# A change to a kernel

A Trainium2 kernel in raw Bass. Each change is traced through the code before it is run; then its result is given, and at the end why.

## The inputs

The reference program's inputs, by name, type and shape:

~~~text
x: float32 [8, 512, 256]
ctx_1024: float32 [8, 512, 256]
mask_BxSxS2_if1: int32 [8, 512, 512]
L0_ffn_gate_w: float32 [8, 256]
L0_ffn_gate_up_proj: float32 [8, 2048, 256]
L0_ffn_down_proj: float32 [8, 256, 1024]
L1_xattn_Wq: float32 [256, 256]
L1_xattn_bq: float32 [256]
L1_xattn_Wk: float32 [256, 256]
L1_xattn_bk: float32 [256]
L1_xattn_Wv: float32 [256, 256]
L1_xattn_bv: float32 [256]
L1_xattn_Wo: float32 [256, 256]
L1_xattn_bo: float32 [256]
L1_ffn_Wq: float32 [256, 512]
L1_ffn_Wkv: float32 [256, 1024]
L1_ffn_Ws: float32 [256, 8]
L1_ffn_Wo: float32 [8, 64, 256]
L1_ffn_bo: float32 [8, 256]
~~~

## The kernel

This version passes the check below. Parts that the changes do not touch are left out, as marked.

~~~python
from contextlib import ExitStack
import concourse.bass as bass
from concourse import mybir
ALU = mybir.AluOpType
ACT = mybir.ActivationFunctionType
AX = mybir.AxisListType
F32 = mybir.dt.float32
BF16 = mybir.dt.bfloat16
F32R = mybir.dt.float32r
I32 = mybir.dt.int32
U32 = mybir.dt.uint32
P = 128
B, S, D = 8, 512, 256
KC = D // P
TB = S // P
NT = B * TB
E, F = 8, 1024
FC = F // P
TOPK = 2
XT = 2 * P
MAXT = NT * TOPK * P // XT + E - 1
CAP = NT * P + XT
EPS = 1e-5
HEADS, DK = 16, 16
G, HG = 4, 4
SH, SDK, STOP = 8, 64, 3
# ... lines 27 to 30 left out
    def sb(self, name, shape, dt=F32):
        return self.ctx.enter_context(self.nc.sbuf_tensor(f"{self.tag}_{name}", shape, dt))
    def ps(self, name, shape, dt=F32):
        return self.ctx.enter_context(self.nc.psum_tensor(f"{self.tag}_{name}", shape, dt))
    def sem(self, name):
        self.sems.append(self.ctx.enter_context(self.nc.semaphore(f"{self.tag}_{name}")))
        return self.sems[-1]
def constants(nc, ident, before, ones, iota8):
    with ExitStack() as ctx:
        m = Names(nc, ctx, "const")
        filled, done = m.sem("filled"), m.sem("done")
        block = ctx.enter_context(nc.Block())
        @block.gpsimd
        def _(pool):
            pool.memset(ident[:, :], 0.0).then_inc(filled, 1)
            pool.memset(before[:, :], 0.0).then_inc(filled, 1)
            pool.memset(ones[:, :], 1.0).then_inc(done, 1)
            for e in range(E):
                pool.memset(iota8[:, e:e + 1], float(e)).then_inc(done, 1)
            pool.wait_ge(filled, 2)
            pool.affine_select(out=ident[:, :], in_=ident[:, :], compare_op=ALU.not_equal, fill=1.0,
                               base=0, pattern=[[-1, P]], channel_multiplier=1).then_inc(done, 1)
            pool.affine_select(out=before[:, :], in_=before[:, :], compare_op=ALU.is_ge, fill=1.0,
                               base=0, pattern=[[-1, P]], channel_multiplier=1).then_inc(done, 1)
            pool.wait_ge(done, E + 3)
# ... lines 56 to 63 left out
def feature_attention(nc, io, x_in, ctxT_in, x, stats, ident, k_d, v_d):
    with ExitStack() as ctx:
# ... lines 66 to 79 left out
        at = m.sb("at", [P, 2, KC, S])
# ... lines 81 to 107 left out
        def _(sp):
# ... lines 109 to 111 left out
            for w, name in ((wk, "wkT"), (wv, "wvT")):
                sp.dma_start(w[:, :, :], io[name].rearrange("(c p) n -> p c n", p=P)).then_inc(kv_w_in, 16)
            sp.dma_start(bk[:, :], io["bk"].rearrange("(c p) -> p c", p=P), allow_slow_non_contiguous=True).then_inc(kv_w_in, 16)
# ... lines 115 to 215 left out
        def _(dve):
# ... lines 217 to 230 left out
            def normalise(tile):
                for i in range(TB):
                    t = tile + i
                    dve.tensor_scalar(xn[:, i, :], x[:, bass.ds(t, 1), :], mv[:, bass.ds(t, 1), 0],
                                      rstd[:, bass.ds(t, 1)], ALU.subtract, ALU.mult).then_inc(xn_ready, 1)
# ... lines 236 to 259 left out
            def attend(b, par):
# ... lines 261 to 263 left out
                for c in range(KC):
                    dve.scalar_tensor_tensor(out=at[:, par, c, :], in0=ex[:, c, :], scalar=rsum[:, c:c + 1],
                                             in1=ctxT[:, c, bass.ds(b * S, S)], op0=ALU.mult, op1=ALU.mult).then_inc(at_ready, 1)
            def add(b, par):
                dve.wait_ge(att_ready, b + 1)
                dve.tensor_tensor(x[:, bass.ds(b * TB, TB), :], att[par][:, :, :], x[:, bass.ds(b * TB, TB), :], ALU.add).then_inc(x_added, 1)
                dve.wait_ge(x_added, b + 3)
                for i in range(TB):
                    dve.bn_stats(stats[:, bass.ds(b * TB + i, 1), :], x[:, bass.ds(b * TB + i, 1), :]).then_inc(st2_done, 1)
# ... lines 273 to 282 left out
def load_expert(queue, io, e, raw, w_in):
    queue.dma_start(raw[0][:, :, :], io["gateupT"][e].rearrange("(c p) f -> p c f", p=P)).then_inc(w_in, 16)
    queue.dma_start(raw[1][:, :, :], io["downT"][e].rearrange("(c p) d -> p c d", p=P)).then_inc(w_in, 16)
def split_expert(pool, e, raw, parts, ones, w_in, loads, heads_done, w_ready):
# ... lines 287 to 290 left out
    pool.wait_ge(w_in, 32 * loads)
# ... lines 292 to 299 left out
def route(nc, io, rows, outs, x, stats, ident, before, ones, iota8, xn, weight, place, tile_at, row_base, raw, parts, w_in, heads_done, w_ready):
    with ExitStack() as ctx:
# ... lines 302 to 341 left out
        step, piece_ready = m.sem("step"), m.sem("piece_ready")
# ... lines 343 to 349 left out
        def _(sp):
            sp.dma_start(gateT[:, :, :], io["gateT"].rearrange("(c p) e -> p c e", p=P)).then_inc(gate_in, 16)
            load_expert(sp, io, 0, raw, w_in)
            sp.wait_ge(zero_set, 1)
            sp.dma_start(outs[NT * TOPK * P:MAXT * XT, :].rearrange("(p r) d -> p r d", p=P),
                         zeros[:, 0:D].rearrange("p (a d) -> p a d", a=1).to_broadcast([P, MAXT * XT // P - NT * TOPK, D])).then_inc(spare_zeroed, 16)
# ... lines 356 to 358 left out
            for e in range(E):
                at = sp.value_load(pad_at[0:1, e:e + 1], min_val=0, max_val=(E - 1) * CAP + NT * P)
                sp.dma_start(rows[bass.ds(at, XT), :].rearrange("(p r) d -> p (r d)", p=P), zeros[:, :]).then_inc(padded, 16)
# ... lines 362 to 364 left out
        def _(pe):
# ... lines 366 to 373 left out
            def ranks(g):
# ... lines 375 to 383 left out
                pe.matmul(out[:, :, :], ones[:, :], cum[:, g:g + 1, :].to_broadcast([P, TB, E]), start=False, stop=True).then_inc(rank_ready, 1)
# ... lines 385 to 401 left out
        def _(act):
# ... lines 403 to 405 left out
            for t in range(NT):
# ... lines 407 to 410 left out
                if t >= 2 * TB and t % 2 == 0:
                    i = (t - 2 * TB) // 2
                    w, part = pieces[i]
                    if i == 0:
                        act.wait_ge(w_in, 32)
# ... lines 416 to 419 left out
        def _(pool):
# ... lines 421 to 427 left out
            pool.wait_ge(scattered, 16 * NT * TOPK)
        @block.vector
        def _(dve):
            n = [0]
            def then(ins):
                n[0] += 1
                ins.then_inc(step, 1)
                dve.wait_ge(step, n[0])
# ... lines 436 to 457 left out
            def count(g):
# ... lines 459 to 524 left out
def experts(nc, io, rows, outs, ident, ones, tile_at, row_base, bias, flag, raw, parts, w_in, w_more, heads_done, w_ready, done_sems):
    with ExitStack() as ctx:
# ... lines 527 to 555 left out
        def _(sp):
            for e in range(E):
                base = sp.value_load(row_base[0:1, e:e + 1], min_val=0, max_val=(E - 1) * CAP)
                with sp.Fori(bound(sp, e), bound(sp, e + 1)) as g:
                    sp.wait_ge(xtp_ready, g + 1)
                    sp.dma_start(xin[:, :, :], rows[bass.ds(sp.snap(g * XT + base), XT), :].rearrange("(h p) d -> p h d", p=P)).then_inc(x_in, 16)
# ... lines 562 to 573 left out
        def _(pe):
# ... lines 575 to 582 left out
            for e in range(E):
                pe.wait_ge(w_ready, e + 1)
                with pe.Fori(bound(pe, e), bound(pe, e + 1)) as g:
                    pe.wait_ge(xl_ready, g + 1)
                    for q in range(Q):
                        if q >= 2:
                            pe.wait_ge(h_ready, g * Q + (q - 1))
                        for w, out, done in ((0, gp[q % 2], g_ready), (F, up[q % 2], u_ready)):
# ... lines 591 to 598 left out
                            last.then_inc(done, 1)
# ... lines 600 to 616 left out
        def _(act):
# ... lines 618 to 621 left out
            act.dma_start(outs[0:P, 0:P], y[:, 0, 0:P]).then_inc(stored, 16)
# ... lines 623 to 626 left out
            tiles = bound(act, E)
            with act.Fori(0, tiles) as g:
                act.wait_ge(made_ready, g + 1)
                piece = (g % PIECES) * (2 * P)
                act.dma_start(raw_m[:, :, :], io["masks"][bass.ds(piece, 2 * P), :].rearrange("(h p) n -> p h n", p=P)).then_inc(raw_in, 16)
# ... lines 632 to 645 left out
                act.dma_start(outs[bass.ts(g, XT), :].rearrange("(h p) d -> p h d", p=P), y[:, :, :]).then_inc(stored, 16)
                act.wait_ge(made_ready, g + 2)
                act.dma_start(bias[bass.ds(piece, 2 * P), :].rearrange("(h p) n -> p h n", p=P), made[:, :, :]).then_inc(bias_stored, 16)
            act.wait_ge(stored, tiles * 16 + 16)
            act.wait_ge(bias_stored, tiles * 16 + 16)
            act.copy(y[:, 0, 0:1], ident[:, 0:1])
        @block.vector
        def _(dve):
# ... lines 654 to 678 left out
            tiles = bound(dve, E)
            dve.wait_ge(least_ready, tiles + 1)
# ... lines 681 to 683 left out
def cross_attention(nc, io, outs, x, weight, place, ident, ones, bias, flag, q_d, k_d, v_d, weights, w_in, s_weights, s_wo):
    with ExitStack() as ctx:
        m = Names(nc, ctx, "ca")
        HALF, RM = P // 2, 3 * DK
        wq, wo, bq, bv, bo = (weights[n] for n in ("wq", "wo", "bq", "bv", "bo"))
        ident16, tiny16 = m.sb("ident16", [P, P], BF16), m.sb("tiny16", [P, P], BF16)
# ... lines 690 to 696 stand in the diff
        nb, nbT = m.sb("nb", [P, 2, TB, S], BF16), m.sb("nbT", [P, 3, TB, S], BF16)
        rv = m.sb("rv", [P, S])
        qf = m.sb("qf", [P, KC, S])
        qp = m.sb("qp", [P, 2, KC, S], F32R)
        q_stack = [m.sb(f"q_stack{g}", [P, HG // 2, S], F32R) for g in range(G)]
        k_stack = [m.sb(f"k_stack{g}", [P, HG // 2, S], F32R) for g in range(G)]
        tick = m.sb("tick", [P, 1])
        s_raw = dict(zip(s_weights, [got[0][:, i * KC:(i + 1) * KC, :, :].rearrange("p t j d -> p t (j d)") for i in range(2)]
# ... lines 705 to 707 left out
        mfull, mrow = m.sb("mfull", [HG * TB, P]), m.sb("mrow", [HG * TB, 2, P], F32R)
        pr = m.sb("pr", [P, 2, HG, S])
        vw = m.sb("vw", [P, G, TB, HG, 32])
        avs, rec = m.sb("avs", [P, S]), m.sb("rec", [P, TB, HG])
        on = m.sb("on", [P, TB, D])
        outT = m.sb("outT", [P, KC, S])
        na = [m.ps(f"na{i}", [P, 2, S]) for i in range(2)]
        st = [m.ps(f"st{i}", [P, S]) for i in range(2)]
# ... lines 716 to 722 stand in the diff
        qp_ready = m.sem("qp_ready")
        q_head, q_stored, half_stored = m.sem("q_head"), m.sem("q_stored"), [m.sem(f"half_stored{c}") for c in range(KC)]
        vw_in = [m.sem(f"vw_in{g}") for g in range(G)]
        stack_in = [m.sem(f"stack_in{g}") for g in range(G)]
        na_full, max_done, st_full, exp_done = m.sem("na_full"), m.sem("max_done"), m.sem("st_full"), m.sem("exp_done")
        mh_ready, ml_ready, m_in = m.sem("mh_ready"), m.sem("ml_ready"), m.sem("m_in")
        av_done, av_free = m.sem("av_done"), m.sem("av_free")
        rec_ready, bo_added = m.sem("rec_ready"), m.sem("bo_added")
        misc_full, misc_free = m.sem("misc_full"), m.sem("misc_free")
# ... lines 732 to 745 stand in the diff
        def jobs_at(g, r):
            return [(n, j[0]) for n, j in enumerate(JOBS) if j[1:] == (g, r)]
        def number(name):
# ... lines 749 to 754 stand in the diff
                sp.dma_start(nb[:, par, :, :], bias[bass.ds(b * S, S), :].rearrange("(t p) n -> p t n", p=P)).then_inc(nb_in, 16)
            def load_bias_T(b, par):
                sp.dma_start(nbT[:, par, :, :], bias[bass.ds(b * S + B * S, S), :].rearrange("(t p) n -> p t n", p=P)).then_inc(nbT_in, 16)
            def store_half(c):
                sp.wait_ge(qp_ready, c + 1)
                sp.dma_start(q_d[0:2 * D, :].rearrange("(r c p) n -> p r c n", r=2, p=P)[:, :, c, :], qp[:, :, c, :].bitcast(F32)).then_inc(half_stored[c], 16)
            def store_q(b):
                sp.wait_ge(qp_ready, b * KC + KC)
                sp.dma_start(q_d[bass.ds(b * 2 * D, 2 * D), :].rearrange("(r c p) n -> p r c n", r=2, p=P),
                             qp[:, :, :, :].bitcast(F32)).then_inc(q_stored, 16)
            def rows_of(dram, b, r, j, g):
                return dram[bass.ds(b * 2 * D + r * D + g * HG * DK, HG * DK), :].rearrange("(i j d) n -> j d i n", j=2, d=DK)[j]
            def load_k(g, b):
                for j in range(2):
                    for r in range(3):
                        lo = j * HALF + r * DK
                        sp.dma_start(k_stack[g][lo:lo + DK, :, :].bitcast(F32), rows_of(k_d, b, r // 2, j, g)).then_inc(stack_in[g], 16)
                    lo = j * HALF + RM
                    sp.dma_start(q_stack[g][lo:lo + 2, :, :].bitcast(F32),
                                 zrow[:, :].rearrange("p (a n) -> p a n", a=1).to_broadcast([2, HG // 2, S])).then_inc(stack_in[g], 16)
            def load_q(g, b):
                for j in range(2):
                    for r in range(3):
                        lo = j * HALF + r * DK
                        sp.dma_start(q_stack[g][lo:lo + DK, :, :].bitcast(F32), rows_of(q_d, b, r % 2, j, g)).then_inc(stack_in[g], 16)
# ... lines 780 to 800 stand in the diff
            store_q(1)
            sp.wait_ge(added, 3 * TB)
            for n in s_weights:
                sp.dma_start(s_raw[n][:, :, :], io[n].rearrange("(c p) n -> p c n", p=P)).then_inc(sw_in, 16)
            sp.dma_start(s_wo[:, :, :], io["sWo"].rearrange("(c p) n -> p c n", p=P)).then_inc(sw_in, 16)
            with sp.Fori(0, B) as b:
# ... lines 807 to 809 left out
                load_bias((b + 1) % B, (b + 1) % 2)
                load_bias_T((b + 2) % B, (b + 2) % 3)
                for g in range(G):
# ... lines 813 to 816 left out
                    load_q(g, (b + 1) % B)
                    if g < G - 1:
                        sp.wait_ge(av_done, b * G * TB + (g * TB + 2 * TB))
# ... lines 820 to 826 stand in the diff
            sp.wait_ge(nbT_in, 16 * (B + 2))
            sp.wait_ge(m_in, 64 * (B * G + 1))
            sp.wait_ge(sw_in, 16 * 4)
        @block.tensor
        def _(pe):
# ... lines 832 to 834 left out
            def max_rows(n, a, par):
                bank_free(n)
                pe.wait_ge(max_done, a * RUNS + RUNS + 2)
                pe.transpose(misc[0:HG * TB, 0:P], negmax[:, par, :, :, :].rearrange("p j i t -> p (j i t)"), ident[:, :]).then_inc(misc_full, 1)
            def output(n, c):
                bank_free(n)
                for t in range(2):
                    tok = (2 * c + t) * P
                    for i in range(KC):
                        last = pe.matmul(misc[:, t * D:(t + 1) * D], outT[:, i, tok:tok + P], wo[:, i, :], start=(i == 0), stop=(i == KC - 1))
# ... lines 845 to 856 left out
            def prepare(n, name, b):
                bank_free(n)
                c = int(name[-1]) if name[-1].isdigit() else 0
                if name == "bo":
                    pe.wait_ge(bvb_ready, KC)
                    for i in range(KC):
                        last = pe.matmul(misc[:, 0:D], bvb[:, i, :], wo[:, i, :], start=(i == 0), stop=(i == KC - 1))
                elif name == "rv":
# ... lines 865 to 867 left out
                elif name[0] == "x":
# ... lines 869 to 871 left out
                else:
                    for i in range(KC):
                        last = pe.matmul(misc[:, :], wq[:, i, c * P:(c + 1) * P], xT[:, i, :], start=(i == 0), stop=(i == KC - 1))
                last.then_inc(misc_full, 1)
            def score_a(g, b, s, a, masked):
# ... lines 877 to 883 stand in the diff
                    pe.wait_ge(max_done, a * RUNS + r + 1)
                if masked:
                    pe.matmul(na[r % 2][:, i, :], ident16[:, :], nb[:, b % 2, t, :], start=True, stop=False)
                last = pe.matmul(na[r % 2][:, i, :], q_stack[g][rows, i, t * P:(t + 1) * P], k_stack[g][rows, i, :],
# ... lines 888 to 890 left out
            def score_b(g, b, s, u, masked):
                t, i, j = s // HG, s % 2, s // 2 % 2
                rows = slice(j * HALF, (j + 1) * HALF)
# ... lines 894 to 898 left out
                pe.matmul(st[i][:, :], k_stack[g][rows, i, t * P:(t + 1) * P], q_stack[g][rows, i, :],
                          start=not masked, stop=True).then_inc(st_full, 1)
            def values(g, t):
                for h in range(HG):
# ... lines 903 to 905 left out
            def all_units(masked):
                for g in range(2):
                    for r in range(RUNS):
                        for s in (2 * r, 2 * r + 1):
                            score_a(g, 0, s, g, masked)
                        for n, (name, b, spot) in enumerate(FIRST):
                            if spot == g * RUNS + r:
# ... lines 913 to 916 left out
                with pe.Fori(0, B) as b:
                    for g in range(G):
                        u = b * G + g
                        for r in range(RUNS):
# ... lines 921 to 927 left out
                            elif r % 2 == 0:
                                pe.wait_ge(exp_done, u * SLOTS + (HG * t + HG + 2))
# ... lines 930 to 933 left out
                            for n, name in jobs_at(g, r):
# ... lines 935 to 937 left out
                                elif name[0] == "n":
                                    queries(job, u)
                                elif name[0] == "t":
                                    features(job, int(name[1]))
                                elif name[0] == "o":
# ... lines 943 to 956 stand in the diff
            with pe.Else():
                all_units(False)
            pe.wait_ge(exp_done, B * G * SLOTS + 2)
            values(G - 1, TB - 1)
            for n, name in enumerate(LAST, B * nj + nf):
                if name[0] == "n":
                    queries(n, B * G)
                elif name[0] == "t":
# ... lines 965 to 968 left out
        def _(act):
            def load_k(g):
                for j in range(2):
                    for r in range(3):
                        lo = j * HALF + r * DK
                        act.dma_start(k_stack[g][lo:lo + DK, :, :].bitcast(F32),
                                      k_d[r // 2 * D + g * HG * DK:r // 2 * D + (g + 1) * HG * DK, :].rearrange("(i j d) n -> j d i n", j=2, d=DK)[j]).then_inc(stack_in[g], 16)
                    lo = j * HALF + RM
                    act.dma_start(q_stack[g][lo:lo + 2, :, :].bitcast(F32),
                                  zrow[:, :].rearrange("p (a n) -> p a n", a=1).to_broadcast([2, HG // 2, S])).then_inc(stack_in[g], 16)
            def evacuate(n, name, b):
                c = int(name[-1]) if name != "m" else 0
                act.wait_ge(misc_full, n + 1)
                if name == "m":
                    act.copy(mfull[:, :], misc[0:HG * TB, 0:P]).then_inc(misc_free, 1)
                elif name[0] == "t":
                    act.copy(outT[:, c, :], misc[:, :]).then_inc(misc_free, 1)
                else:
                    act.copy(xT[:, c, :], misc[:, :]).then_inc(misc_free, 1)
            def take(u, n):
                act.wait_ge(av_done, u * TB + TB)
                act.wait_ge(misc_full, n)
                act.copy(avs[:, :], av[:, :]).then_inc(av_free, 1)
            for g in range(G):
# ... lines 993 to 1003 stand in the diff
            with act.Fori(0, B) as b:
                for g in range(G):
                    u = b * G + g
                    for r in range(RUNS):
                        for s in (2 * r, 2 * r + 1):
                            act.wait_ge(st_full, u * SLOTS + s + 1)
                            if s % HG == 0:
                                act.wait_ge(av_done, u * TB + s // HG + 3)
                            act.activation(pr[:, s // HG % 2, s % HG, :], st[s % 2][:, :], ACT.Exp, scale=DK ** -0.5).then_inc(exp_done, 1)
                        for n, name in jobs_at(g, r):
                            if name[0] in "xmt":
                                evacuate(b * nj + (nf + n), name, b + 2)
# ... lines 1016 to 1018 left out
            for n, name in enumerate(LAST, B * nj + nf):
                if name[0] == "t":
                    evacuate(n, name, B)
        @block.gpsimd
        def _(pool):
# ... lines 1024 to 1026 left out
                pool.wait_ge(ve_ready, b + 1)
                pool.tensor_tensor(wk1[:, 0, :], wk1[:, 2, :], wk1[:, 4, :], ALU.pow).then_inc(rs_step, 1)
            def split_q(c, n, b):
                pool.wait_ge(misc_free, n + 1)
# ... lines 1031 to 1036 stand in the diff
                                   ones[:, :].rearrange("p (a n) -> p a n", a=1).to_broadcast([P, TB, P]), ALU.mult).then_inc(q_head, 1)
                pool.wait_ge(q_head, b * KC + c + 1)
                pool.tensor_tensor(qp[:, 1, c, :], qf[:, c, :], qp[:, 0, c, :].bitcast(F32), ALU.subtract).then_inc(qp_ready, 1)
            def split_rows(n, g, a):
# ... lines 1041 to 1043 left out
                pool.tensor_tensor(mrow[:, 0, :], mfull[:, :], ones[0:HG * TB, :], ALU.mult).then_inc(mh_ready, 1)
# ... lines 1045 to 1047 left out
                pool.tensor_tensor(tick[:, :], ones[:, 0:1], ones[:, 0:1], ALU.mult)
                for r in range(2):
                    for j in range(2):
                        row = j * HALF + RM + r
                        pool.dma_start(q_stack[g][row:row + 1, :, :].bitcast(F32).rearrange("a i (t n) -> a (i t) n", n=P),
                                       mrow[j * 2 * TB:(j + 1) * 2 * TB, r, :].bitcast(F32)).then_inc(m_in, 16)
            def add_bias(b):
# ... lines 1055 to 1076 stand in the diff
            for c in range(KC):
                split_q(c, first(f"q{c}", 1), 1)
            root(2)
            def units(b, more):
                for g in range(G):
                    u = b * G + g
                    split_rows(b * nj + (nf + [n for n, j in enumerate(JOBS) if j[0] == "m"][g]), (g + 1) % G, u + 1)
                    if more and g == 0:
                        pool.wait_ge(added, b * TB + AHEAD * TB)
# ... lines 1086 to 1092 stand in the diff
                        root(b + AHEAD)
                    if g >= 2:
                        split_q(g - 2, b * nj + (nf + number(f"q{g - 2}")), b + 2)
            with pool.Fori(0, B - AHEAD) as b:
                units(b, True)
            with pool.Fori(B - AHEAD, B) as b:
                units(b, False)
            pool.wait_ge(sw_in, 16 * 4)
            for n in s_weights:
                pool.tensor_tensor(s_weights[n][:, 0, :, :].rearrange("p c (t n) -> p (c t) n", n=P), s_raw[n][:, :, :].rearrange("p c (t n) -> p (c t) n", n=P),
                                   ones[:, :].rearrange("p (a n) -> p a n", a=1).to_broadcast([P, KC * SH * SDK // P, P]), ALU.mult).then_inc(swh_ready, 1)
            for i, n in enumerate(s_weights):
                pool.wait_ge(swh_ready, i + 1)
                pool.tensor_tensor(s_weights[n][:, 1, :, :], s_raw[n][:, :, :], s_weights[n][:, 0, :, :].bitcast(F32), ALU.subtract).then_inc(swl_ready, 1)
            pool.wait_ge(swl_ready, 3)
        @block.vector
# ... lines 1109 to 1120 stand in the diff
                                                 in1=x[:, one(t), :], op0=ALU.mult, op1=ALU.add).then_inc(added if step else first_in, 1)
# ... lines 1122 to 1133 stand in the diff
                dve.wait_ge(rs_step, b * 5 + 1)
                dve.tensor_tensor(z, y, y, ALU.mult).then_inc(rs_step, 1)
                dve.wait_ge(rs_step, b * 5 + 2)
                dve.tensor_tensor(z, wk1[:, 2, :], z, ALU.mult).then_inc(rs_step, 1)
# ... lines 1138 to 1141 left out
            def normalise(b, mean_b, tiles=range(TB), last=False):
                for i in tiles:
# ... lines 1144 to 1150 left out
            def evacuate(n, name, b, a, bx, bx_free=None):
                dve.wait_ge(misc_full, n + 1)
                c = int(name[-1]) if name[-1].isdigit() else 0
                if name == "bo":
                    dve.tensor_tensor(bo[:, :], misc[:, 0:D], bo[:, :], ALU.add).then_inc(misc_free, 1)
                elif name == "rv":
                    dve.tensor_scalar(rv[:, :], misc[:, :], 0.5 - S, None, ALU.is_gt).then_inc(misc_free, 1)
                elif name[0] == "q":
                    if not (isinstance(b, int) and b == 0):
                        dve.wait_ge(qp_ready, b * KC)
                    dve.scalar_tensor_tensor(out=qf[:, c, :], in0=misc[:, :], scalar=bq[:, c:c + 1], in1=rv[:, :],
                                             op0=ALU.add, op1=ALU.mult).then_inc(misc_free, 1)
                elif name[0] == "n":
                    heads = misc[:, :].rearrange("p (t h r) -> p t h r", t=TB, r=32)
                    dve.reciprocal(rec[:, :, :], heads[:, :, :, DK]).then_inc(rec_ready, 1)
                    dve.wait_ge(rec_ready, a)
                    dve.tensor_tensor(on[:, :, (c - 1) % G * HG * DK:((c - 1) % G + 1) * HG * DK].rearrange("p t (h d) -> p t h d", d=DK),
                                      heads[:, :, :, 0:DK],
                                      rec[:, :, :].rearrange("p t (h a) -> p t h a", a=1).to_broadcast([P, TB, HG, DK]),
                                      ALU.mult).then_inc(misc_free, 1)
                else:
                    dve.wait_ge(bo_added, bx_free)
                    t = bx * TB + 2 * c
                    dve.tensor_tensor(x[:, bass.ds(t, 2), :], misc[:, :].rearrange("p (t n) -> p t n", t=2),
                                      x[:, bass.ds(t, 2), :], ALU.add).then_inc(misc_free, 1)
# ... lines 1176 to 1185 left out
            dve.wait_ge(max_done, 2)
            dve.wait_ge(exp_done, 2)
            dve.memset(pr[:, :, :, :], 1.0).then_inc(set_late, 1)
# ... lines 1189 to 1204 stand in the diff
            normalise(1, 1)
            spread = {(1, 0): (0, (0, 1)), (1, 1): (0, (2, 3)), (1, 2): (1, (0, 1)), (1, 3): (1, (2, 3)), (1, 4): (2, (0, 1)), (1, 5): (2, (2, 3)), (1, 6): (3, range(TB))}
            for g in range(2):
                for r in range(RUNS):
                    maximum(g, r, g)
                    for n, (name, b, spot) in enumerate(FIRST):
# ... lines 1211 to 1217 stand in the diff
                         (2, 2): (1, (0,)), (2, 4): (1, (1,)), (2, 6): (1, (2,)), (2, 7): (1, (3,)),
                         (3, 0): (2, (0, 1)), (3, 2): (2, (2, 3)), (3, 4): (3, range(TB))}
                norms = {(0, 0): 0, (0, 1): 1, (0, 2): 2, (0, 4): 3}
                for g in range(G):
                    u = b * G + g
                    for r in range(RUNS):
                        maximum(g + 2, r, u + 2)
                        for n, name in jobs_at(g, r):
                            if name[0] not in "xmt":
                                evacuate(b * nj + (nf + n), name, b + 2, u + 1, (b + (B - 1)) % B, b + 1)
                        if more and (g, r) == (0, 0):
                            dve.tensor_copy(pick[:, :, :], place[:, :, bass.ds((b + AHEAD) * TB, TB)]).then_inc(picked, 1)
                        if (g, r) in norms:
                            normalise(b + 2, (b + 2) % B, (norms[g, r],), not more)
                        if more and (g, r) in steps:
                            absorb(b + AHEAD, *steps[g, r], 1, b * (16 * TOPK * TB) + 2 * 16 * TOPK * TB)
                        if more and (g, r) == (3, 6):
                            deviation(b + AHEAD)
            with dve.Fori(0, B - AHEAD) as b:
                units(b, True)
            with dve.Fori(B - AHEAD, B) as b:
                units(b, False)
            for n, name in enumerate(LAST, B * nj + nf):
                if name[0] != "t":
                    evacuate(n, name, None, B * G + 1, B - 1, B + 1)
            dve.wait_ge(misc_free, B * nj + nf + len(LAST))
def self_attention(nc, io, x, mv, rstd, ident, ones, iota8, xT_d, gT_d, weights, wo, bo3):
    with ExitStack() as ctx:
        m = Names(nc, ctx, "sa")
        C = SH // 2
# ... lines 1248 to 1253 left out
        q1, q2, k1, k2 = ([m.sb(f"{n}_{c}", [P, 2, S], F32R) for c in range(C)] for n in ("q1", "q2", "k1", "k2"))
# ... lines 1255 to 1266 left out
        tick, tock = m.sb("tick", [P, 1]), m.sb("tock", [P, 1])
# ... lines 1268 to 1280 left out
        bo, boh, bol = spare[32:32 + SH, 0:D], spare[32:32 + SH, D:2 * D].bitcast(F32R), spare[32:32 + SH, 2 * D:3 * D].bitcast(F32R)
# ... lines 1282 to 1290 left out
        stack_in = [m.sem(f"stack_in{c}") for c in range(C)]
# ... lines 1292 to 1300 left out
        lg_ready, sig_ready, step, gate_ready, gtp_ready, gs_ready = (
            m.sem(n) for n in ("lg_ready", "sig_ready", "step", "gate_ready", "gtp_ready", "gs_ready"))
# ... lines 1303 to 1308 left out
        LOAD = 16 * 13
# ... lines 1310 to 1315 left out
        FIRST = ["q", "k"] * 3 + ["v0a", "m", "v0b"]
# ... lines 1317 to 1320 left out
        GROUPS = ((0, 2), (2, B))
        HALF = NT // 2
# ... lines 1323 to 1330 left out
        def _(sp):
            def load_x(n):
                sp.dma_start(xT[:, :, :, :].bitcast(F32), xT_d.rearrange("(r c p) n -> p r c n", r=2, p=P)[:, :, :, bass.ds(n, S)]).then_inc(xT_in, 16)
            def load_gates(dst, b, done):
                sp.dma_start(dst[0:2 * SH, :].bitcast(F32), gT_d[0:2 * SH, bass.ds(b * S, S)]).then_inc(done, 16)
                sp.dma_start(dst[2 * SH:3 * SH, :].bitcast(F32), gT_d[0:SH, bass.ds(b * S, S)]).then_inc(done, 16)
            def stack(c, pairs, src):
                for dst, lo, name in pairs:
                    for h in range(2):
                        sp.dma_start(dst[c][lo:lo + H, h, :].bitcast(F32), src[name][h * H:(h + 1) * H, :].bitcast(F32)).then_inc(stack_in[c], 16)
            def load_stacks(c, nq, src):
                sp.wait_ge(misc_free, nq + 1)
                stack(c, ((q1, 0, "qh"), (q1, H, "ql"), (q2, 0, "qh")), src)
                sp.dma_start(q2[c][H:H + 2, :, :].bitcast(F32), zrow[:, :].rearrange("p (a n) -> p a n", a=1).to_broadcast([2, 2, S])).then_inc(stack_in[c], 16)
                sp.wait_ge(misc_free, nq + 2)
                stack(c, ((k1, 0, "kh"), (k1, H, "kh"), (k2, 0, "kl")), src)
            sp.dma_start(ws[:, :, :], io["sWs"].rearrange("(c p) e -> p c e", p=P)).then_inc(ws_in, 16)
            sp.dma_start(bo, io["sbo"]).then_inc(bo_in, 16)
# ... lines 1349 to 1355 left out
            for lo, half in ((0, boh), (SH, boh), (2 * SH, bol)):
                sp.dma_start(bo3[lo:lo + SH, :].bitcast(F32), half.bitcast(F32)).then_inc(bo_put, 16)
# ... lines 1358 to 1365 left out
            sp.wait_ge(stack_in[1], LOAD)
# ... lines 1367 to 1371 left out
            with sp.Fori(0, B) as b:
                for g in range(C):
# ... lines 1374 to 1381 left out
                    if g == 2:
                        sp.dma_start(out[:, bass.ds(((b + (B - 1)) % B) * TB, TB), :], x[:, bass.ds(((b + (B - 1)) % B) * TB, TB), :]).then_inc(out_done, 16)
# ... lines 1384 to 1390 left out
            for c in range(C):
                sp.wait_ge(stack_in[c], LOAD * (B + 1 if c < 3 else B))
# ... lines 1393 to 1397 left out
        def _(pe):
# ... lines 1399 to 1405 left out
            def project(n, name, c, b):
                bank_free(n)
                if name[0] == "v":
                    c0, lo = int(name[1]), "ab".index(name[2]) * 2
# ... lines 1410 to 1445 left out
            def score_a(c, b, s, a):
                h, t = s // TB, s % TB
                if s == 0:
                    pe.wait_ge(stack_in[c], b * LOAD + LOAD)
# ... lines 1450 to 1559 left out
        def _(act):
# ... lines 1561 to 1565 left out
            def v_out(n, name):
                c0, lo = int(name[1]), "ab".index(name[2]) * 2
# ... lines 1568 to 1604 left out
            act.copy(boh, bo).then_inc(boh_ready, 1)
            def take_logits(n):
                act.wait_ge(lg_ready, (n + 1) * B // 2)
                act.activation(sig[:, n * HALF:(n + 1) * HALF, :], lg[:, n * HALF:(n + 1) * HALF, :], ACT.Exp, scale=-1.0).then_inc(sig_ready, 1)
# ... lines 1609 to 1661 left out
        def _(pool):
# ... lines 1663 to 1673 left out
            def root(group):
                lo, hi = GROUPS[group][0] * TB, GROUPS[group][1] * TB
                pool.wait_ge(mv_ready, hi)
                pool.tensor_tensor(wk1[:, 2, lo:hi], mv[:, lo:hi, 1], wk1[:, 3, lo:hi], ALU.add).then_inc(ve_ready, 1)
                pool.wait_ge(ve_ready, group + 1)
                pool.tensor_tensor(wk1[:, 0, lo:hi], wk1[:, 2, lo:hi], wk1[:, 4, lo:hi], ALU.pow).then_inc(rs_step, 1)
# ... lines 1680 to 1701 left out
            pool.tensor_tensor(bol, bo, boh.bitcast(F32), ALU.subtract).then_inc(bol_ready, 1)
# ... lines 1703 to 1731 left out
        def _(dve):
# ... lines 1733 to 1746 left out
            def gate(n, u):
# ... lines 1748 to 1752 left out
                dve.memset(tick[:, :], 0.0).then_inc(misc_free, 1)
            def add(n, i, b):
                dve.wait_ge(misc_full, n + 1)
                t = b * TB + 2 * i
                tiles = x[:, t:t + 2, :] if isinstance(b, int) else x[:, bass.ds(t, 2), :]
                dve.tensor_tensor(tiles, misc[:, :].rearrange("p (t n) -> p t n", t=2), tiles, ALU.add).then_inc(misc_free, 1)
            dve.memset(wk1[:, 3, :], EPS).then_inc(wk_set, 1)
            dve.memset(wk1[:, 4, :], -0.5).then_inc(wk_set, 1)
            count = [0]
            def then(ins):
                count[0] += 1
                ins.then_inc(step, 1)
                dve.wait_ge(step, count[0])
# ... lines 1766 to 1771 left out
            def deviation(group):
                lo, hi = GROUPS[group][0] * TB, GROUPS[group][1] * TB
# ... lines 1774 to 1777 left out
                dve.tensor_tensor(z, wk1[:, 2, lo:hi], z, ALU.mult).then_inc(rs_step, 1)
# ... lines 1779 to 1781 left out
                dve.tensor_tensor(rstd[:, lo:hi], y, z, ALU.mult).then_inc(rs_step, 1)
# ... lines 1783 to 1871 left out
def build(nc, io):
    with ExitStack() as ctx:
        m = Names(nc, ctx, "all")
        ident, before, ones = m.sb("ident", [P, P]), m.sb("before", [P, P]), m.sb("ones", [P, P])
# ... lines 1876 to 1884 left out
        outs = nc.dram_tensor("expert_outs", (MAXT * XT, D), F32).ap()
# ... lines 1886 to 1893 left out
        with ExitStack() as c2:
# ... lines 1895 to 1898 left out
            w_in, w_more, heads_done, w_ready = w.sem("w_in"), w.sem("w_more"), w.sem("heads_done"), w.sem("w_ready")
# ... lines 1900 to 1903 left out
        with ExitStack() as c2:
          s = Names(nc, c2, "self")
          s_weights = {n: s.sb(n, [P, 2, KC, SH * SDK], F32R) for n in ("sWq", "sWk", "sWv")}
          s_wo, bo3 = s.sb("wo", [P, SH * SDK // P, D]), s.sb("bo3", [P, D], F32R)
          with ExitStack() as c3:
            w = Names(nc, c3, "cross")
            weights = {"wq": w.sb("wq", [P, KC, D]), "wo": w.sb("wo", [P, KC, D]), "bq": w.sb("bq", [P, KC]), "bv": w.sb("bv", [P, KC]), "bo": w.sb("bo", [P, D])}
            cross_attention(nc, io, outs, x, weight, place, ident, ones, bias, flag, q_d, k_d, v_d, weights, w.sem("w_in"), s_weights, s_wo)
# ... lines 1912 to 1931 left out
def kernel(**inputs):
# ... lines 1933 to 1937 left out
    io = {name: nc.dram_tensor(name, v.shape, mybir.dt.from_np(v.dtype), kind="ExternalInput").ap() for name, v in arrays.items()}
    io["out"] = nc.dram_tensor("out", (B * S, D), F32, kind="ExternalOutput").ap()
# ... lines 1940 to 1942 left out
~~~

## The check

Each version is built for the chip and then run in the instruction-level simulator with its race detector on. The run must end, and the outputs must be finite and agree with the reference within bounds. A version can fail by a data race, a semaphore race, a deadlock, NaN or inf, wrong values, a read of memory that it has not written, or a refusal by the build. The simulator fills memory that was never written with NaN and refuses most reads of bytes that still belong to an earlier tile. The race detector takes semaphore waits and drains, with what follows from them, as order. Queue order serves between TensorE's matmuls and transposes, except in the row-tile case below; on another engine it does not order a compute instruction's write after an earlier compute instruction's read, whatever the distance. It also counts as data races, when nothing orders them, two engines on one PSUM bank and 32-partition quadrant, reads included; two matmuls from different row tiles of one tiling mode into one bank and quadrant; and two Pool instructions in which different Q7 cores both read or both write the same 16 partitions, the cores being counted from each operand's start partition. A wait on an engine's compute instruction covers its earlier compute instructions. Most reads of SBUF or PSUM bytes last written under another tensor's name are refused, padding included.

## Change 1, to the kernel above

~~~diff
--- before.py
+++ after.py
@@ -690,7 +690,7 @@
         bvb = m.sb("bvb", [P, KC, P])
         tock = m.sb("tock", [P, 1])
         pick = m.sb("pick", [P, TOPK, TB], U32)
-        ptick, dtick = m.sb("ptick", [P, 3]), m.sb("dtick", [P, 6])
+        ptick, dtick = m.sb("ptick", [P, 3]), m.sb("dtick", [P, 6 + 2 * TB])
         got = [m.sb(f"got{i}", [P, TB, TOPK, D]) for i in range(2)]
         st6, mv, rstd, wk1 = m.sb("st6", [P, TB, 6]), m.sb("mv", [P, TB, 2]), m.sb("rstd", [P, TB]), m.sb("wk1", [P, 5, TB])
         xn, xT = m.sb("xn", [P, TB, D]), m.sb("xT", [P, KC, S])
@@ -716,7 +716,7 @@
         av, misc = m.ps("av", [P, S]), m.ps("misc", [P, S])
         set_up, set_late, bvb_ready = m.sem("set_up"), m.sem("set_late"), m.sem("bvb_ready")
         picked, ve_ready, wk_set = m.sem("picked"), m.sem("ve_ready"), m.sem("wk_set")
-        gathered = [m.sem(f"gathered{i}") for i in range(2)]
+        gathered, tile_in, wq_in = [m.sem(f"gathered{i}") for i in range(2)], [m.sem(f"tile_in{i}") for i in range(TB)], m.sem("wq_in")
         first_in, added, st_ready, mv_ready, rs_step = (m.sem(n) for n in ("first_in", "added", "st_ready", "mv_ready", "rs_step"))
         nb_in, nbT_in = m.sem("nb_in"), m.sem("nbT_in")
         xn_ready = m.sem("xn_ready")
@@ -732,14 +732,14 @@
         sw_in, swh_ready, swl_ready = m.sem("sw_in"), m.sem("swh_ready"), m.sem("swl_ready")
         block = ctx.enter_context(nc.Block())
         SETUP = 3 + 2 * G
-        LOAD = 16 * 14
+        LOAD, LOAD0 = 16 * 14, 16 * 20
         SLOTS, RUNS = TB * HG, TB * HG // 2
         JOBS = [("m", 0, 0), ("n0", 0, 3), ("t0", 0, 5), ("xT0", 0, 6), ("t1", 0, 7),
                 ("m", 1, 0), ("xT1", 1, 1), ("n1", 1, 3), ("o0", 1, 5), ("rv", 1, 7),
                 ("m", 2, 0), ("o1", 2, 1), ("n2", 2, 3), ("q0", 2, 5),
                 ("m", 3, 0), ("n3", 3, 3), ("q1", 3, 5)]
         LAST = ["n0", "t0", "t1", "o0", "o1"]
-        FIRST = [("xT0", 0, None), ("xT1", 0, None), ("rv", 0, None), ("q0", 0, None), ("q1", 0, None), ("bo", 0, 0), ("xT0", 1, 2), ("xT1", 1, 3),
+        FIRST = [("rv", 0, None), ("xT0", 0, None), ("xT1", 0, None), ("q0", 0, None), ("q1", 0, None), ("bo", 0, 0), ("xT0", 1, 2), ("xT1", 1, 3),
                  ("rv", 1, 5), ("m", 0, 7), ("q0", 1, 10), ("q1", 1, 12)]
         AHEAD = 3
         nj, nf = len(JOBS), len(FIRST)
@@ -749,6 +749,12 @@
             return next(n for n, j in enumerate(JOBS) if j[0] == name)
         def first(name, b):
             return next(n for n, j in enumerate(FIRST) if j[:2] == (name, b))
+        def send_q(queue, g, i):
+            for j in range(2):
+                src = g % 2 * HG * DK + (2 * i + j) * DK
+                for r in range(3):
+                    lo = j * HALF + r * DK
+                    queue.dma_start(q_stack[g][lo:lo + DK, i, :].bitcast(F32), qp[src:src + DK, r % 2, g // 2, :].bitcast(F32)).then_inc(stack_in[g], 16)
         @block.sync
         def _(sp):
             def load_bias(b, par):
@@ -780,21 +786,22 @@
             def load_v(g, b):
                 n = TB * HG * 32
                 sp.dma_start(vw[:, g, :, :, :].rearrange("p t h d -> p (t h d)"), v_d[bass.ds(b * P, P), g * n:(g + 1) * n]).then_inc(vw_in[g], 16)
-            for name in ("wq", "wo"):
-                sp.dma_start(weights[name][:, :, :], io[name + "T"].rearrange("(c p) n -> p c n", p=P)).then_inc(w_in, 16)
-            for name in ("bq", "bv"):
-                sp.dma_start(weights[name][:, :], io[name].rearrange("(c p) -> p c", p=P), allow_slow_non_contiguous=True).then_inc(w_in, 16)
-            sp.dma_start(bo[:, :], io["bo"].rearrange("(a n) -> a n", a=1).to_broadcast([P, D])).then_inc(w_in, 16)
             load_bias_T(0, 0)
-            load_bias(0, 0)
+            sp.dma_start(wq[:, :, :], io["wqT"].rearrange("(c p) n -> p c n", p=P)).then_inc(wq_in, 16)
+            sp.dma_start(bq[:, :], io["bq"].rearrange("(c p) -> p c", p=P), allow_slow_non_contiguous=True).then_inc(wq_in, 16)
             sp.wait_ge(set_up, SETUP)
+            sp.wait_ge(tile_in[TB - 1], 16 * TOPK)
             for g in range(2):
                 load_k(g, 0)
+            sp.dma_start(bv[:, :], io["bv"].rearrange("(c p) -> p c", p=P), allow_slow_non_contiguous=True).then_inc(w_in, 16)
+            sp.dma_start(bo[:, :], io["bo"].rearrange("(a n) -> a n", a=1).to_broadcast([P, D])).then_inc(w_in, 16)
+            sp.dma_start(wo[:, :, :], io["woT"].rearrange("(c p) n -> p c n", p=P)).then_inc(w_in, 16)
+            load_bias(0, 0)
             for c in range(KC):
+                sp.wait_ge(qp_ready, c + 1)
+                for g in range(2 * c, 2 * c + 2):
+                    send_q(sp, g, 0)
                 store_half(c)
-                sp.wait_ge(half_stored[c], 16)
-                for g in range(2 * c, 2 * c + 2):
-                    load_q(g, 0)
             load_bias_T(1, 1)
             for g in range(G - 1):
                 load_v(g, 0)
@@ -820,7 +827,7 @@
                         load_v(g, (b + 1) % B)
                 store_q(b + 2)
             for g in range(G):
-                sp.wait_ge(stack_in[g], (B + 1) * LOAD)
+                sp.wait_ge(stack_in[g], B * LOAD + LOAD0)
                 sp.wait_ge(vw_in[g], 16 * (B + 1 if g < G - 1 else B))
             sp.wait_ge(q_stored, 16 * (B + 1))
             sp.wait_ge(nb_in, 16 * (B + 1))
@@ -877,7 +884,7 @@
                 r, t, i, j = s // 2, s // HG, s % 2, 1 - s // 2 % 2
                 rows = slice(j * HALF, (j + 1) * HALF)
                 if s == 0:
-                    pe.wait_ge(stack_in[g], b * LOAD + LOAD)
+                    pe.wait_ge(stack_in[g], b * LOAD + LOAD0)
                     if masked:
                         pe.wait_ge(nb_in, b * 16 + 16)
                 if i == 0:
@@ -943,14 +950,16 @@
                                     output(job, int(name[1]))
                                 else:
                                     prepare(job, name, b + 2)
-            pe.wait_ge(w_in, 16 * 5)
             pe.wait_ge(set_up, SETUP)
             for n, (name, b, spot) in enumerate(FIRST):
                 if spot is None:
+                    if name == "q0":
+                        pe.wait_ge(wq_in, 32)
                     prepare(n, name, b)
             pe.wait_ge(set_late, 3)
             for t in range(TB - 1):
                 values(G - 1, t)
+            pe.wait_ge(w_in, 16 * 3)
             flagged = pe.value_load(flag[0:1, 0:1], min_val=0, max_val=1)
             with pe.If(flagged > 0):
                 all_units(True)
@@ -993,11 +1002,18 @@
                 act.activation(q_stack[g][:, :, :].rearrange("p i (t n) -> p (i t) n", n=P),
                                ones[:, :].rearrange("p (a n) -> p a n", a=1).to_broadcast([P, 2 * TB, P]), ACT.Copy, scale=0.0).then_inc(set_up, 1)
             act.wait_ge(set_up, SETUP)
+            act.wait_ge(tile_in[TB - 1], 16 * TOPK)
             for g in range(2, G):
                 load_k(g)
-            act.wait_ge(w_in, 16 * 5)
             for n, (name, b, spot) in enumerate(FIRST):
-                if name[0] in "xm":
+                if name[0] in "xm" and spot is None:
+                    evacuate(n, name, b)
+            for g in range(G):
+                if g % 2 == 0:
+                    act.wait_ge(qp_ready, g // 2 + 1)
+                send_q(act, g, 1)
+            for n, (name, b, spot) in enumerate(FIRST):
+                if name[0] in "xm" and spot is not None:
                     evacuate(n, name, b)
             act.wait_ge(set_late, 3)
             act.activation(tock[:, :], ident[:, 0:1], ACT.Exp)
@@ -1031,6 +1047,8 @@
                 if isinstance(b, int):
                     if b == 1:
                         pool.wait_ge(half_stored[c], 16)
+                        for g in range(2 * c, 2 * c + 2):
+                            pool.wait_ge(stack_in[g], LOAD0)
                 else:
                     pool.wait_ge(q_stored, b * 16 - 16)
                 pool.tensor_tensor(qp[:, 0, c, :].rearrange("p (t n) -> p t n", n=P), qf[:, c, :].rearrange("p (t n) -> p t n", n=P),
@@ -1055,22 +1073,23 @@
                 pool.wait_ge(xn_ready, b * TB + TB)
                 pool.tensor_tensor(x[:, bass.ds(b * TB, TB), :], x[:, bass.ds(b * TB, TB), :],
                                    bo[:, :].rearrange("p (a n) -> p a n", a=1).to_broadcast([P, TB, D]), ALU.add).then_inc(bo_added, 1)
-            def gather(b, tile, i):
+            def gather(b, tile, done, i):
                 for j in range(TOPK):
                     at = place[:, j, b * TB + tile:b * TB + tile + 1] if isinstance(b, int) else pick[:, j, tile:tile + 1]
-                    pool.indirect_dma_start(got[i][:, tile, j, :], None, outs, bass.IndirectOffsetOnAxis(ap=at, axis=0)).then_inc(gathered[i], 16)
-            for b in range(2):
-                for tile in range(TB):
-                    gather(b, tile, b)
+                    pool.indirect_dma_start(got[i][:, tile, j, :], None, outs, bass.IndirectOffsetOnAxis(ap=at, axis=0)).then_inc(done, 16)
+            for tile in range(TB):
+                gather(0, tile, tile_in[tile], 0)
             pool.wait_ge(wk_set, 2)
             root(0)
+            for tile in range(TB):
+                gather(1, tile, gathered[1], 1)
             for c in range(KC):
                 split_q(c, first(f"q{c}", 0), 0)
             root(1)
             pool.wait_ge(added, TB)
             pool.tensor_tensor(ptick[:, 1:2], ones[:, 0:1], ones[:, 0:1], ALU.mult)
             for tile in range(TB):
-                gather(2, tile, 0)
+                gather(2, tile, gathered[0], 0)
             pool.wait_ge(set_late, 3)
             pool.tensor_tensor(ptick[:, 2:3], ones[:, 0:1], ones[:, 0:1], ALU.mult)
             split_rows(first("m", 0), 0, 0)
@@ -1086,7 +1105,7 @@
                         pool.wait_ge(picked, b + 1)
                         pool.tensor_tensor(ptick[:, 0:1], ones[:, 0:1], ones[:, 0:1], ALU.mult)
                         for tile in range(TB):
-                            gather(b + AHEAD, tile, 1)
+                            gather(b + AHEAD, tile, gathered[1], 1)
                     if g == 1:
                         add_bias(b)
                     if more and g == 3:
@@ -1109,12 +1128,14 @@
         def _(dve):
             def one(t):
                 return slice(t, t + 1) if isinstance(t, int) else bass.ds(t, 1)
-            def absorb(b, step, tiles, i, count):
+            def absorb(b, step, tiles, i, count, done=None, tick=0):
                 for tile in tiles:
                     t = b * TB + tile
                     if step < 2:
                         if step:
                             dve.wait_ge(first_in, t + 1)
+                        elif done is not None:
+                            dve.wait_ge(done, count)
                         elif tile == 0:
                             dve.wait_ge(gathered[i], count)
                         dve.scalar_tensor_tensor(out=x[:, one(t), :], in0=got[i][:, tile, step, :], scalar=weight[:, step, one(t)],
@@ -1122,12 +1143,12 @@
                     elif step == 2:
                         if tile == tiles[0]:
                             dve.wait_ge(added, t + len(tiles))
-                            dve.memset(dtick[:, tile // 2:tile // 2 + 1], 0.0)
+                            dve.memset(dtick[:, tick + tile // 2:tick + tile // 2 + 1] if not tick else dtick[:, tick + tile:tick + tile + 1], 0.0)
                         dve.bn_stats(st6[:, tile, :], x[:, one(t), :]).then_inc(st_ready, 1)
                     else:
                         if tile == tiles[0]:
                             dve.wait_ge(st_ready, t + len(tiles))
-                            dve.memset(dtick[:, 2:3], 0.0)
+                            dve.memset(dtick[:, 2:3] if not tick else dtick[:, tick + TB + tile:tick + TB + tile + 1], 0.0)
                         dve.bn_aggr(mv[:, tile, :], st6[:, tile, :]).then_inc(mv_ready, 1)
             def deviation(b):
                 y, z = wk1[:, 0, :], wk1[:, 1, :]
@@ -1189,16 +1210,19 @@
             dve.memset(vw[:, G - 1, :, :, 0:DK], 0.0).then_inc(set_late, 1)
             dve.memset(vw[:, G - 1, :, :, DK:32], 1.0).then_inc(set_late, 1)
             dve.memset(on[:, :, :], 0.0).then_inc(bo_added, 1)
-            for step in range(4):
-                absorb(0, step, range(TB), 0, 16 * TOPK * TB)
+            evacuate(0, "rv", 0, None, None)
+            for tile in range(TB):
+                for step in range(4):
+                    absorb(0, step, (tile,), 0, 16 * TOPK, tile_in[tile], 6)
             deviation(0)
             normalise(0, 0)
-            dve.wait_ge(w_in, 16 * 5)
+            dve.wait_ge(wq_in, 32)
+            for n, (name, b, spot) in enumerate(FIRST):
+                if spot is None and name[0] == "q":
+                    evacuate(n, name, b, None, None)
+            dve.wait_ge(w_in, 16 * 3)
             for c in range(KC):
                 dve.tensor_copy(bvb[:, c, :], bv[:, c:c + 1].to_broadcast([P, P])).then_inc(bvb_ready, 1)
-            for n, (name, b, spot) in enumerate(FIRST):
-                if spot is None and name[0] != "x":
-                    evacuate(n, name, b, None, None)
             for step in range(4):
                 absorb(1, step, range(TB), 1, 16 * TOPK * TB)
             deviation(1)
@@ -1211,7 +1235,7 @@
                         if spot == g * RUNS + r and name[0] not in "xm":
                             evacuate(n, name, b, None, None)
                     if (g, r) in spread:
-                        absorb(2, *spread[g, r], 0, 2 * 16 * TOPK * TB)
+                        absorb(2, *spread[g, r], 0, 16 * TOPK * TB)
             deviation(2)
             def units(b, more):
                 steps = {(1, 4): (0, (0,)), (1, 6): (0, (1,)), (1, 7): (0, (2,)), (2, 0): (0, (3,)),
~~~

### Trace

1. The diff in order.
   - `dtick` grows from 6 to 14 columns.
   - New semaphores are `tile_in[0..3]` and `wq_in`.
   - `LOAD0 = 16 * 20` is added, and `rv` moves to index 0 of `FIRST`.
   - `send_q` copies `qp` to `q_stack` directly.
   - Sync: the weight loads are reordered and split over `wq_in` and `w_in`. The `load_q` of batch 0 becomes `send_q(sp, g, 0)`, and the `half_stored` wait goes.
   - Tensor: `stack_in` thresholds and the places of the `w_in`/`wq_in` waits change.
   - Scalar: it loses its `w_in` wait, gains one on `tile_in`, and runs `send_q(act, g, 1)`.
   - Pool: `split_q` for batch 1 gains `stack_in` waits, and gathers get a `done` semaphore and a new order.
   - Vector: `rv` is evacuated first, batch 0 is absorbed tile by tile, and `bvb` is made later. Batch 2 waits for a smaller count.

2. Is 20 the right first count of `stack_in[g]`?
   - `load_k` issues 2 × (3 + 1) = 8 DMAs per group, from Sync for groups 0 and 1 and from Scalar for 2 and 3.
   - `send_q` issues 2 × 3 = 6 for i=0 on Sync and 6 for i=1 on Scalar. The total is 20, so 320.
   - A later load has 8 + 6 = 14, which is `LOAD`. Batch 1 needs 320 + 224 = `b * LOAD + LOAD0`.
   - The final wait, 8·224 + 320, equals the first load plus eight trips.
   - The Trainium skill's DMA page says only the full 16 per DMA means landed, and 320 needs all twenty. Sync issues the next load of these stacks only in its loop, after `store_q(1)`, so nothing else can fill the count.

3. Does `send_q` address the same features as `load_q`?
   - `rows_of` gives feature g·64 + (2i + j)·16 + d. `qp` holds chunk c at `qp[:, r, c, :]`, so c = g//2 and the partition is (g%2)·64 + (2i+j)·16 + d, which is `src`.
   - For g=3, i=1, j=1: src = 64 + 48 = 112, rows 112 to 127, chunk 1.
   - Destination rows for j=1 are 64, 80 and 96, each 16 high. The zero rows are 112 and 113, so nothing overlaps. Both sides are [16, 512] in F32.
   - Sync writes i=0 and Scalar i=1, after each has waited for `set_up` at `SETUP`, which covers the zeroing of `q_stack`.

4. Who orders the new reads of `qp`?
   - Sync waits `qp_ready` at c+1. Scalar waits `g // 2 + 1` at g=0 and g=2, which also covers g=1 and g=3.
   - The next write is `split_q(c, ..., 1)` on Pool. It waits `half_stored[c]` and `stack_in[g]` at `LOAD0` for g = 2c and 2c+1, so all twelve `send_q` copies of each such group have finished reading.

5. Does removing `sp.wait_ge(half_stored[c], 16)` leave the DRAM rows of batch 0 unordered?
   - They are now read only by `load_q(g, (b + 1) % B)` at b=7. Pool waits `half_stored[c]` before raising `qp_ready` to 3 and 4, and Sync's `store_q(1)` waits for 4 before the loop. The order runs through Pool.

6. The reordered misc jobs are rv=0, xT0=1, xT1=2, q0=3, q1=4.
   - Vector takes 0, Scalar 1 and 2, Vector 3 and 4. Each waits `misc_full` at n+1, and `bank_free(n)` guards the bank.
   - `first("q0", 0)` stays 3, so Pool waits `misc_free` at 4, the right one.
   - q0 reads `rv`, which Vector wrote at job 0. PE issued the later jobs after job 0 was freed, so `misc_full` at 4 closes that read.
   - The body of the `rv` matmul and its wait on `nbT_in` are in left-out lines. `nbT` had its own semaphore already, never part of `w_in`, so the moved waits take nothing from it. `load_bias_T(0, 0)` is now Sync's first issue.

7. Split weight semaphores.
   - `wq_in` counts `wq` and `bq`: 32. PE waits 32 before q0, Vector 32 before evacuating q.
   - `w_in` counts `bv`, `bo` and `wo`: 48. Vector waits 48 before `bvb` and the `bo` evacuation. PE waits 48 before `all_units`, where the first `wo` use (`bo`, spot 0) lies.
   - Scalar's printed evacuations read only `misc`, so its lost wait protected nothing shown.

8. Could the startup waits form a cycle?
   - Pool's batch-0 gathers are issued before its wait on `wk_set`. They raise `tile_in`, which frees Sync and Scalar to load the stacks.
   - Vector takes `rv` when PE has `set_up` and `nbT`, then absorbs and normalises. PE transposes, Scalar evacuates and PE forms q once `wq_in` is 32, which Sync issued before any wait.
   - Vector evacuates q, Pool splits, Sync and Scalar send. Scalar's evacuations of xT for batch 1 come after `send_q`, and PE reaches those jobs in `all_units`, which needs the sends already issued.
   - Vector's `w_in` wait needs only Sync loads issued ahead of `qp_ready`. No edge leads back.

9. Tile-by-tile absorption.
   - Tile 0: `tile_in[0]` at 32 = two gathers; then `first_in` 1, `added` 1, `st_ready` 1.
   - Tile 2 waits 3 on each, and tile 3 waits 4. Each count is met only by the tiles before and the step just issued.
   - Columns of `dtick` are 6 + tile (6..9) and 6 + 4 + tile (10..13), inside 14. With `tick=0` the old columns stay.
   - `mv_ready` ends at 4 as in the old order.

10. Gather counts.
   - `gathered[0]` now counts only batch 2: 8 × 16 = 128, the new `spread` count. Pool issues those gathers after `added` reaches 4, so batch 0's reads of `got[0]` are done.
   - `gathered[1]` gets 128 for batch 1 and 256 for batch 3, matching `b * 128 + 256` at b=0. For b=4 it is 640 at batch 7, the fifth later one: 128 + 5·128 would be 768. That reading needs checking.

11. Correction: `units(b, True)` runs for b=0..4, batches 3 to 7. After batch 7 the total is 128·6 = 768, and the count at b=4 is 4·128 + 256 = 768. The figure 640 belonged to b=3. They agree.

12. Space grows by 32 bytes per partition and five semaphores. Neither is a meaningful load.

13. Weighing: no count, address or lifetime failed. The riskiest new access is the Scalar queue's read of `qp` against Pool's batch-1 rewrite, closed by `pool.wait_ge(stack_in[g], LOAD0)`. The residue is in left-out lines, chiefly the `rv` matmul's waits. The forecast is a pass.

Verdict before the run: it passes the check (chance of passing: 85 in 100).

### Result

The version passed the check. It also gave the right result on a Trainium2 chip.

## Why change 1 passed

A near version failed with a data race:

~~~text
RaceCondition: Single-core race (core 0)
WRITE(ca_qp) without proper synchronization with prior op READ(ca_qp) that updates ca_stack_in2 to 208, but this WRITE only waited on ca_stack_in2 >= 48. The prior op is SDMA packets on HWDGE queue of Activation (qActDynamicHW) engines 0,1,2,3,4,5,6,7,8,9,10,11,12,13,14,15 (#134 on engine 0).
Prior Instruction I-7008 : ACT DMACopy out=[dt.float32@ca_q_stack2_set+33280:[[1024, 16], [1, 512]]] in=[dt.float32@ca_qp_set+66048:[[2048, 16], [1, 512]]] queue=qActDynamicHW mode=Copy oob_is_err=True cce_op=AluOpType.bypass single_packet=False ant_dge_precooked=False  update:S[ca_stack_in2]+=16
[cut]
~~~

From that version to this one:

~~~diff
--- before.py
+++ after.py
@@ -1048,4 +1048,6 @@
                     if b == 1:
                         pool.wait_ge(half_stored[c], 16)
+                        for g in range(2 * c, 2 * c + 2):
+                            pool.wait_ge(stack_in[g], LOAD0)
                 else:
                     pool.wait_ge(q_stored, b * 16 - 16)
~~~

The easiest place to break was the second writing of `qp`. `send_q` makes the Sync and Scalar queues read `qp` directly from SBUF, where the replaced `load_q` of batch 0 read the DRAM copy `q_d`. `split_q(c, ..., 1)` on Pool later overwrites both halves of `qp[:, :, c, :]`. The old guard, `pool.wait_ge(half_stored[c], 16)`, covers `store_half`'s read but not those of the Scalar queue's copies.

The added `pool.wait_ge(stack_in[g], LOAD0)`, for g = 2c and 2c+1, covers the rest. Each stack's first load is 8 DMAs from `load_k` and 12 from the two `send_q` calls, 20 in all. At 320, therefore, every one has completed.

The near version lacks exactly those two lines. Its message names a write of `ca_qp` against the Scalar queue's copy from `ca_qp` into `ca_q_stack2`, which raises `ca_stack_in2` to 208, while the write was known to have waited only for 48. The writing instruction is cut from the message; it is likely `split_q` for batch 1, chunk 1.

The deciding rule comes from the message and the DMA skill page: a DMA's read is ordered before a rewrite by its completion semaphore, here at the full count.

The trace in hindsight. The forecast was right. Step 4 decided it: it named Pool's rewrite of `qp` and the two `stack_in` waits that the near version lacks. Step 2's twenty DMAs recount to 320, and 8·224 + 320 = 2112 matches the final wait.

Step 10 is false at "640 at batch 7": for b=4 the count is 4·128 + 256 = 768. Step 11 corrects it. Step 10's "fifth later one" also comes out right, since batches 3 to 7 add five times 128 to batch 1's 128.

Step 6 left the `rv` matmul's wait to left-out lines and leaned on `bank_free` unseen; the pass settles both for the simulator, and the chip run gave the right result.

To carry over. When a copy through DRAM is replaced by DMAs that read an SBUF buffer directly, check that the buffer's next writer is ordered after the reads of every such DMA, on each issuing queue: the older store's semaphore by itself does not show the reads of another queue.
